# A change to a kernel

A Trainium2 kernel in Tile. Each change is traced through the code before it is run; then its result is given, and at the end why.

## The inputs

From the reference program:

~~~python
kernel_name = 'mk_gnn_preln_d1_gnn_r16_673c24'
~~~

The reference program's inputs, by name, type and shape:

~~~text
x: float32 [1024, 512]
src: int32 [16384]
dst: int32 [16384]
L0_gnn_cond: float32 [16, 256, 512]
L0_gnn_bn_w: float32 [512]
L0_gnn_bn_b: float32 [512]
L0_gnn_gcn_in_w: float32 [512, 512]
L0_gnn_gcn_in_b: float32 [512]
L0_gnn_gcn_out_w: float32 [512, 512]
L0_gnn_gcn_out_b: float32 [512]
L0_gnn_Wq: float32 [4, 512, 512]
L0_gnn_Wk: float32 [4, 512, 512]
L0_gnn_Wv: float32 [4, 512, 512]
L0_gnn_Wo: float32 [4, 512, 512]
L0_gnn_ln2_w: float32 [4, 512]
L0_gnn_ln2_b: float32 [4, 512]
L0_gnn_ln3_w: float32 [4, 512]
L0_gnn_ln3_b: float32 [4, 512]
L0_gnn_geglu_w: float32 [4, 512, 4096]
L0_gnn_geglu_b: float32 [4, 4096]
L0_gnn_ffo_w: float32 [4, 2048, 512]
L0_gnn_ffo_b: float32 [4, 512]
~~~

## The kernel

This version passes the check below. Parts that the changes do not touch are left out, as marked.

~~~python
from contextlib import ExitStack, contextmanager, nullcontext
import concourse.bass as bass
import concourse.tile as tile
from concourse import mybir
from concourse.masks import make_identity
from concourse._compat import with_exitstack
F32 = mybir.dt.float32
F16 = mybir.dt.float16
BF16 = mybir.dt.bfloat16
F32R = mybir.dt.float32r
I32 = mybir.dt.int32
AF = mybir.ActivationFunctionType
OP = mybir.AluOpType
AX = mybir.AxisListType
P = 128
EPS = 1e-5
RSQRT_SEED = float(0x5F3759DF)
TINY = 2.0 ** -12
# ... lines 19 to 46 left out
):
    nc = tc.nc
    N, D = x.shape
    E = src.shape[0]
    BS, M, DC = cond.shape
    L = Wq.shape[0]
    DFF = ffo_w.shape[1]
# ... lines 54 to 56 left out
    KC = D // P
    HP = H // 2
    ET = E // P
# ... lines 60 to 64 left out
    const = ctx.enter_context(tc.tile_pool(name="const", bufs=1))
# ... lines 66 to 68 left out
    rows = ctx.enter_context(tc.tile_pool(name="rows", bufs=1))
# ... lines 70 to 73 left out
    def waiting_for(ins, engine):
        traced = nc.cur_bb.bb.instructions
        n = len(traced)
        yield
        for i in traced[n:]:
            if i.engine == engine:
                tc.add_manual_dep(i, ins.ins.name, mybir.DependencyInfo(
                    mybir.DependencyClass.Sync, mybir.DependencyReason.DATA))
    def bank(name):
        return psum.tile([P, 512], F32, tag="bank", name=name)
    def t512(name, dtype=F32):
        return work.tile([P, 512], dtype, tag="t512", name=name)
# ... lines 86 to 136 left out
    def scaled(xts, mv, rstd, name, to=None):
# ... lines 138 to 157 left out
    gcols = const.tile([P, L * 2 * DFF // P], F32, name="gcols")
# ... lines 159 to 229 left out
    def multiply(to, left, right, cols_of, start, each=lambda ins: ins):
# ... lines 231 to 245 left out
    def begin(l, g, x, of, s1, behind=None):
# ... lines 247 to 255 left out
    gp = graph.enter_context(tc.tile_pool(name="graph", bufs=1))
# ... lines 257 to 297 left out
    high = gp.tile([ET, P], F32, name="high")
# ... lines 299 to 314 left out
    pc = bank("pc")
# ... lines 316 to 330 left out
    (_, load_act, load_pe, load_dve, _), (unsorted,) = nc.values_load_multi_w_load_instructions(total_out, min_val=0,
                                                                   max_val=2 * P)
# ... lines 333 to 380 left out
        for _ in project_steps(*args):
# ... lines 382 to 391 left out
    sums = slot("sums")
# ... lines 393 to 403 left out
        hot = gp.tile([P, P], BF16, tag="low", name=name, bufs=5)
# ... lines 405 to 410 left out
        nc.scalar.activation(off, off, AF.Relu, bias=1.0, scale=-1.0)
# ... lines 412 to 416 left out
    def count(t):
        if t % 8 == 0:
            lows.update(zip(range(t + 4, t + 8), low_hots(t + 4, 4)))
        low = lows.pop(t) if t in lows else low_hot(t, f"lo_{t}")
# ... lines 421 to 423 left out
        for j in touched(t):
            begun = j in acc
# ... lines 426 to 445 left out
    def count_any():
        pe = bank("edges_any")
        for i, of in enumerate((edges_f[:, 2, :], high)):
# ... lines 449 to 454 left out
        for quarter in range(4):
            of = [bank(f"ca_{quarter}_{s}") for s in range(4)]
            n0 = quarter * 2 * P
            for t in range(ET):
                low = low_hot(t, f"la_{quarter}_{t}")
# ... lines 460 to 509 left out
    begun = {"k0": begin(0, 0, "kT", of_k(blocks_of_w(raw_wk), conds[0, 0]), firsts[:, 0, :],
# ... lines 511 to 518 left out
        for _ in steps:
# ... lines 520 to 528 left out
    with waiting_for(rsqrt.first, mybir.EngineType.PE):
# ... lines 530 to 533 left out
    def aggregate(parts, name, emit):
        for ds in [(0, 1), *((d,) for d in range(2, NB))]:
            pa = [bank(f"agg_{name}_{d}") for d in ds]
            for s in range(NB):
                for d, to in zip(ds, pa):
                    for i, part in enumerate(parts):
# ... lines 540 to 544 left out
    def aggregate_turned(pa, counts, parts, sources, half, stop):
        for k in range(KC):
            for s in sources:
                for i, part in enumerate(parts):
# ... lines 549 to 553 left out
            yield k
    def add_left_turned(left, rows, pas):
        for d in range(NB):
            nc.sync.dma_start(left.rearrange("p a b -> p (a b)"), left_dram[d])
            c0 = d % 4 * P
            for k in range(KC):
# ... lines 560 to 565 left out
    parts_pool = graph.enter_context(tc.tile_pool(name="parts", bufs=NB))
    high_rows = [parts_pool.tile([P, 512], F32, tag="high", name=f"high_{nb}") for nb in range(NB)]
    parts_in = of_twelve_bits(high_rows), of_twelve_bits(rows_of("hs_low"))
    for nb in range(NB):
        own, hi = hs_in[nb], high_rows[nb]
        if nb == NB - 1:
            nc.scalar.mul(own, own, root[:, nb:nb + 1])
            nc.scalar.copy(parts_in[0][nb], own)
            last_low = nc.gpsimd.tensor_tensor(parts_in[1][nb], own, hi, OP.subtract)
        else:
            nc.scalar.mul(parts_in[0][nb], own, root[:, nb:nb + 1])
            nc.vector.scalar_tensor_tensor(parts_in[1][nb], own, root[:, nb:nb + 1], hi,
                                           OP.mult, OP.subtract)
    nc.gpsimd.tensor_copy(dinv, root)
    with tc.issue_after(last_low.ins):
        sum_cond(0, turned[0])
    def into_h(d, pa):
        nc.vector.scalar_tensor_tensor(h[d], pa, root[:, d:d + 1], h[d], OP.mult, OP.add)
    def acc_tile(name):
        return accs.tile([P, 512], F32, tag="acc", name=name)
    def norm(blocks, name):
        return dict(zip(blocks, normalised([h[nb] for nb in blocks], name)))
    def turn(xn, to_halves, c0, wcol, bcol, name, by=(0, 1)):
        pt = transposed(xn, name)
        for k in range(KC):
# ... lines 591 to 593 left out
            if by[k % 2]:
                nc.vector.tensor_scalar(to, of, w, b, OP.mult, OP.add)
            else:
                nc.scalar.activation(to, of, AF.Identity, bias=b, scale=w)
    def weight_sums(w, name):
        s = slots_of(2, name)
        blk = blocks_of_w(w)
        s1, s2, s4 = (halves_of(s[i // 2][:, i % 2, :]) for i in range(3))
        weight_sums.last = sums_of_a(nc.gpsimd, *blk, s1, s2, s4)
        weight_sums.spare = s[1][:, 1, :]
        return [blk[0], blk[1], s4, blk[3], s1, s2, blk[2]]
    def seven(name, product, c11, c12, c21, c22, s1=None, beside=lambda ins: None,
              late=lambda: None):
        b, c, d = (bank(f"{n}_{name}") for n in ("pb", "pc", "pd"))
        begun = s1 is not None
        if not begun:
            a = bank(f"pa_{name}")
            product(0, a, True)
            s1 = acc_tile(f"s1_{name}")
            nc.scalar.copy(s1, a)
        product(5, b, True)
        u2 = acc_tile(f"u2_{name}")
        nc.vector.tensor_tensor(u2, b, s1, OP.add)
        product(6, c, True)
        u3 = acc_tile(f"u3_{name}")
        nc.vector.tensor_tensor(u3, c, u2, OP.add)
        product(4, d, True)
        beside(nc.vector.tensor_tensor(c22, halves_of(d), halves_of(u3), OP.add))
        if not begun:
# ... lines 623 to 626 left out
        nc.vector.tensor_tensor(c21, halves_of(c), halves_of(u2), OP.add)
        product(2, d, False)
        return nc.vector.tensor_tensor(c12, halves_of(d), halves_of(u2), OP.add)
    def keys(l, g, wk, begun=None, *beside):
        kT, s1 = begun or (slots_of(2, f"kT_{l}_{g}"), None)
        return kT, seven(f"k_{l}_{g}", of_k(wk, conds[l, g]), *blocks_out(kT), s1, *beside)
    def values(l, g, wv, begun=None, **also):
        v, s1 = begun or (slots_of(2, f"v_{l}_{g}"), None)
# ... lines 635 to 641 left out
    def scores(l, g, qT, kT):
        c0 = (g % 4) * P
        probs = {}
        banks = [bank(f"sc_{l}_{g}_{u}") for u in range(4)]
        halves = (1, 0) if g and g % 2 == 0 else (0, 1)
        for c2 in halves:
            for a in range(2):
                for j in range(2):
                    pj = slice(j * DH, (j + 1) * DH)
                    for b in range(2):
                        with tc.issue_after(mix.last.ins) if g else nullcontext():
# ... lines 653 to 656 left out
        for u in (2 * c2 + j for c2 in halves for j in range(2)):
# ... lines 658 to 660 left out
            pr = t512(f"pr_{l}_{g}_{u}")
            pr3 = pr.rearrange("p (a m) -> p a m", a=2)
            tot = small.tile([P, 2], F32, tag="tot", name=f"tot_{l}_{g}_{u}")
            for a in range(2):
                nc.scalar.activation(pr3[:, a, :], ps3[:, a, :], AF.Exp,
                                     bias=nmax[:, a:a + 1], accum_out=tot[:, a:a + 1])
            inv = small.tile([P, 2], F32, tag="inv", name=f"inv_{l}_{g}_{u}")
            nc.vector.reciprocal(inv, tot)
            for a in range(2):
                scores.last = nc.vector.tensor_scalar(pr3[:, a, :], pr3[:, a, :], inv[:, a:a + 1],
                                                      None, OP.mult)
            probs[u] = pr
        return probs
    def mix(l, g, probs, v, between=lambda: None):
        oT = t512(f"oT_{l}_{g}")
        po = bank(f"po_{l}_{g}")
        def weigh(c2, pTs):
            for a in range(2):
                c = 2 * c2 + a
                for b in range(2):
                    for m in range(MB):
                        for j in range(2):
                            n0 = c * P + b * NPG
                            at = (a * MB + m) * P + b * NPG
                            mix.last = nc.tensor.matmul(
# ... lines 686 to 689 left out
        last = None
        for c2 in dict.fromkeys(u // 2 for u in probs):
            pTs = []
            for j in range(2):
                u = 2 * c2 + j
                pt = transposed(probs[u], f"pr_{l}_{g}_{u}")
                pT = t512(f"pT_{l}_{g}_{u}")
# ... lines 697 to 701 left out
            if last is not None:
                between()
                weigh(*last)
            last = (c2, pTs)
        weigh(*last)
        nc.vector.tensor_copy(oT, po)
        return oT
    def attn_out(l, g, oT, wo):
        pw = bank(f"pw_{l}_{g}")
# ... lines 711 to 714 left out
    def wo_sums(wo):
        b11, b12, b21, b22 = (wo[k][:, :, d * M:(d + 1) * M] for k in range(2) for d in range(2))
        sums = four_wide("wo_sums")
        t1, t2, t3, t4 = (halves_of(sums[:, i, :]) for i in range(4))
        for to, of, less in ((t1, b12, b11), (t3, b22, b12), (t2, b22, t1), (t4, b21, t2)):
            nc.gpsimd.tensor_tensor(to, of, less, OP.subtract)
        return [b11, b21, b22, t4, t1, t2, t3]
    def pair_sums(l, g, oTs):
# ... lines 723 to 725 left out
        s, more = acc_tile(f"os_{n}"), acc_tile(f"om_{n}")
        s1, s2, s4 = (halves_of(x) for x in (s[:, :M], s[:, M:], more[:, :M]))
        t.tensor_tensor(s1, a21, a22, OP.add)
        t.tensor_tensor(a21, a11, a21, OP.subtract)
        t.tensor_tensor(s2, s1, a11, OP.subtract)
        t.tensor_tensor(s4, a12, s2, OP.subtract)
        return [a11, a12, s4, a22, s1, s2, a21], more[:, M:], acc_tile(f"ou_{n}")
    def attn_out_pair(g, left, p1, kept, right, ab, cd, each=lambda ins: ins):
# ... lines 734 to 736 left out
        def product(i, to, start):
            multiply(to, left[i], right[i], [(0, P, 0, M)], start, each)
        u2, p7 = kept[:, :M], kept[:, M:]
# ... lines 740 to 743 left out
        yield
# ... lines 745 to 747 left out
        nc.vector.tensor_tensor(u2, b, p1, OP.add)
        t.tensor_tensor(p7, p7, u2, OP.add)
        t.tensor_tensor(h22, p7, h22, OP.add)
        yield
# ... lines 752 to 755 left out
        t.tensor_tensor(h21, u2, h21, OP.add)
        yield
        product(2, d, False)
        nc.vector.tensor_tensor(h12, d, h12, OP.add)
        t.tensor_tensor(h12, u2, h12, OP.add)
# ... lines 761 to 766 left out
        return load_w(ffo_w[l][r * D:(r + 1) * D, :], f"wff_{l}_{r}")
    def geglu_weights(l, r, wval, wgate):
        s = slots_of(3, f"ges_{l}_{r}")
        sums_of_a(nc.gpsimd, *wval, *wgate, *s)
        return order7([*wval, *wgate], *s)
    def out_weights(t, l, r, wff):
        s = slots_of(2, f"wffs_{l}_{r}")
        b11, b12, b21, b22 = (wff[k][:, :, d * M:(d + 1) * M] for k in range(2) for d in range(2))
        t1, t2, t4 = (halves_of(s[i // 2][:, i % 2, :]) for i in range(3))
        sums_of_b(t, b11, b12, b21, b22, t1, t2, t4)
        return [b11, b21, b22, t4, t1, t2, b12]
    class Quad:
        def __init__(self, l, r, c, left, right, f):
# ... lines 780 to 788 stand in the diff
            self.s1 = acc_tile(f"gs1_{self.n}")
            nc.scalar.copy(self.s1, self.a)
        def second(self):
            self.product(1, self.a, False)
# ... lines 793 to 821 stand in the diff
        sums_of_a(t, *blk, s1, s2, s4)
        return order7(blk, s1, s2, s4)
    def quarters(room):
        return [room[:, k, j * M:(j + 1) * M] for k in range(2) for j in range(2)]
    def inner_right(t, b11, b12, b21, b22, rooms):
        t1, t2, t3, t4 = rooms
        for to, of, less in ((t1, b12, b11), (t3, b22, b12), (t2, b22, t1), (t4, b21, t2)):
            t.tensor_tensor(to, of, less, OP.subtract)
        return [b11, b21, b22, t4, t1, t2, t3]
    INNER = (0, 5), (6, 4)
    def inner_lefts(left, rooms):
        return {i: inner_left(nc.gpsimd, left[i], *rooms[3 * n:3 * n + 3])
                for n, i in enumerate(INNER[0] + INNER[1])}
    def inner_right_of(i, right, rooms):
        return inner_right(nc.gpsimd, *quarters(right[i]), rooms)
    class InStep:
        def seven_of(self, two):
            a, b, c, d = (bank(f"{self.x}{y}_{self.n}_{two[0]}") for y in "abcd")
            w = self.w
            s1, u2 = self.sums(two)
            def product(k, to, start):
                for n, i in enumerate(two):
                    left, right = self.step(i, k)
                    tc.keep_in_program_order(
                        nc.tensor.matmul(to[:, n * M:(n + 1) * M], left, right,
                                         start=start and n == 0, stop=True, skip_group_check=True))
            def add(to, x, y):
                return nc.vector.tensor_tensor(to, halves_of(x), halves_of(y), OP.add)
# ... lines 850 to 852 left out
            add(halves_of(u2), b, s1)
            product(6, c, True)
            add(halves_of(s1), c, u2)
# ... lines 856 to 860 left out
            add(w[1][:, :, :M], c, u2)
            product(2, d, False)
            self.last = add(w[0][:, :, M:], d, u2)
            return (a, b, c, d), [[x[:, n, :] for x in w] for n in range(2)]
        def sums(self, two):
            return [acc_tile(f"{self.x}{y}_{self.n}_{two[0]}") for y in "su"]
        def run(self, meanwhile=lambda: None, beside=lambda *banks: iter(())):
# ... lines 868 to 874 left out
            others = beside(x, y)
            for q in (1, 0):
                self.product(1, 1 - q, a[1 - q])
                nc.vector.tensor_tensor(w5[q], c[q], w5[q], OP.add)
                nc.scalar.copy(d[q], w5[q])
                self.first(1 - q, a[1 - q])
                self.upper(q, d[q], w7[q])
                next(others, None)
            with tc.issue_after(self.last.ins):
                meanwhile()
            for q in range(2):
                self.product(3, q, c[q])
                self.lower(q, c[q], w7[q], a[q])
                next(others, None)
            for q in range(2):
# ... lines 890 to 907 stand in the diff
        pin(nc.gpsimd.tensor_tensor(s.bitcast(F32R), h, l, OP.subtract))
    def columns_of(t):
        return t.rearrange("p (b k c) -> p b k c", k=2, c=P)
    def flat(t):
        return t.rearrange("p a b -> p (a b)")
    class Chunk:
        def __init__(self, l, r, c):
            self.n, self.c = f"{l}_{r}_{c}", c
            self.cv = l * 2 * DFF // P + r * KC + c
            self.x = [flat(slot(f"gxa_{self.n}")), t512(f"gxb_{self.n}")]
            if c % 2 == 0:
                tag = ("row", "last")[c // 2]
                Chunk.room = rows.tile([P, D], F32, tag=tag, name=f"gy_{self.n}")
            self.last = columns_of(Chunk.room)[:, c % 2]
            for k, n in enumerate((2, 1)):
# ... lines 923 to 927 left out
            self.parts = [None, None]
        def sums(self):
            a, b = (columns_of(x) for x in self.x)
            for to, x, y, op in ((a[:, 3], a[:, 2], b[:, 1], OP.add),
                                 (a[:, 2], a[:, 0], a[:, 2], OP.subtract),
                                 (a[:, 1], a[:, 3], a[:, 0], OP.subtract),
                                 (self.last, b[:, 0], a[:, 1], OP.subtract)):
                pin(nc.gpsimd.tensor_tensor(to, x, y, op))
        def split(self, low):
            if low:
                to = [t512(f"g{n}b_{self.n}") for n in "hls"]
            else:
                to = [flat(slot(f"g{n}a_{self.n}")) for n in "hls"]
            split_left(self.x[low], *to)
            self.parts[low] = [columns_of(t.bitcast(F32R)) for t in to]
        def part(self, i, which):
            n = SPLIT.index(i)
            return self.parts[n // 4][which][:, n % 4]
        def multiply(self, i, which, to, start, stop):
            for k in range(2):
                pin(nc.tensor.matmul(to, self.part(i, which)[:, k, :],
                                     self.rights[i][which].bitcast(F32R)[:, k, :],
                                     start=start and k == 0, stop=stop and k == 1,
                                     skip_group_check=True))
        def begin(self, i):
            to = self.banks[i] = bank(f"g{i}_{self.n}")
# ... lines 954 to 956 left out
        def scale(self, i):
            to = self.begin(i)
            pin(nc.scalar.mul(to, to, 1.0 + TINY))
        def scale_onto(self, i, term):
            to = self.begin(i)
            pin(nc.vector.scalar_tensor_tensor(to, to, 1.0 + TINY, term, OP.mult, OP.add))
# ... lines 963 to 966 left out
        def gate(self, to, of):
            cg = self.cv + DFF // P
            pin(nc.scalar.activation(to, of, AF.Gelu, bias=gcols[:, cg:cg + 1]))
        def steps(self, sum_next, split_low):
            n, bias = self.n, gcols[:, self.cv:self.cv + 1]
            def add(to, x, y):
                pin(nc.vector.tensor_tensor(to, x, y, OP.add))
# ... lines 974 to 976 left out
            yield
            s1, u2, u3 = (acc_tile(f"g{x}_{n}") for x in ("s1", "u2", "u3"))
            pin(nc.scalar.copy(s1, self.end(0)))
            self.scale(6)
            yield
            add(u2, self.end(5), s1)
            yield
            sum_next()
            self.scale(4)
            add(u3, self.end(6), u2)
            self.scale_onto(1, s1)
            g1 = acc_tile(f"g1_{n}")
            d = self.end(4)
            add(g1, d, u3)
            self.gate(g1, g1)
            self.scale_onto(3, u3)
            split_low()
            yield
            a = self.end(1)
            yield
            g0 = acc_tile(f"g0_{n}")
            self.gate(g0, self.end(3))
            for k in range(2):
                pin(nc.tensor.matmul(d, self.last[:, k, :], self.rights[2][:, k, :], start=False,
                                     stop=k == 1, skip_group_check=True))
            f0, f1 = self.f.of(self.c)
            pin(nc.vector.scalar_tensor_tensor(f0, a, bias, g0, OP.add, OP.mult))
            add(d, d, u2)
            yield
            pin(nc.vector.scalar_tensor_tensor(f1, d, bias, g1, OP.add, OP.mult))
    class KeyPair(InStep):
        x = "k"
        def __init__(self, l, g, wk, lefts, rights, right):
            self.n, self.left, self.right = f"{l}_{g}", wk, right
            self.inner = lefts, rights
            self.w = slots_of(2, f"kw_{l}_{g}")
            self.kT = slots_of(4, f"kT_{l}_{g}")
            self.su = [acc_tile(f"k{y}_{self.n}") for y in "su"]
        def sums(self, two):
            return self.su
        def step(self, i, k):
            lefts, rights = self.inner
            return lefts[i][k], rights[i][k]
        def product(self, i, q, to):
            for k in range(2):
                for n, right in enumerate(self.right):
                    tc.keep_in_program_order(
                        nc.tensor.matmul(to[:, n * M:(n + 1) * M],
                                         self.left[i][:, k, q * P:(q + 1) * P],
                                         right[i][:, k, :], start=False, stop=k == 1,
                                         skip_group_check=True))
        def to(self, d, q, b):
            return self.kT[2 * d + q][:, :, b * M:(b + 1) * M]
        def of(self, n):
            return lambda c2, a: self.kT[2 * c2 + a][:, n, :]
# ... lines 1032 to 1041 left out
        of = conds[l, g], conds[l, g + 1]
        return {i: inner_right(nc.gpsimd, *(x[i][:, k, :] for k in range(2) for x in of), quarters(room))
                for i, room in zip(INNER[0] + INNER[1], rooms)}
    class Gated:
        def __init__(self, l, r):
            self.n, self.tiles, self.s = f"{l}_{r}", [], None
        def of(self, c):
            if c == len(self.tiles):
                self.tiles.append(slot(f"fT_{self.n}_{c}"))
            return [self.tiles[c][:, i, :] for i in range(2)]
        def sums(self, c, t=nc.vector, each=lambda ins: ins):
            if c < 2:
                a11, a21 = self.of(c)
                each(t.tensor_tensor(a21, a11, a21, OP.subtract))
                return
            if c == 2:
                self.s = slots_of(3, f"fs_{self.n}")
            (a11, a21), (a12, a22) = self.of(c - 2), self.of(c)
            s1, s2, s4 = (x[:, c % 2, :] for x in self.s)
            each(t.tensor_tensor(s2, a22, a21, OP.subtract))
            each(t.tensor_tensor(s1, s2, a11, OP.add))
            Gated.last = each(t.tensor_tensor(s4, a12, s2, OP.subtract))
        def left(self):
            blocks = [[self.of(2 * j + k)[i] for k in range(2)] for i in range(2) for j in range(2)]
            return order7(blocks, *([x[:, k, :] for k in range(2)] for x in self.s))
# ... lines 1067 to 1077 stand in the diff
        a, b, c, d = (bank(f"{x}_{n}") for x in ("fa", "fb", "fc", "fd"))
        h11, h12, h21, h22 = (hall[:, 4 * i + 2 * s:4 * i + 2 * s + 2, j * M:(j + 1) * M]
                              for i in range(2) for j in range(2))
        def product(i, to, start):
            for q in range(2):
                for k in range(2):
                    each(nc.tensor.matmul(to[:, q * M:(q + 1) * M],
                                          left[i][k][:, (2 * s + q) * P:(2 * s + q + 1) * P],
                                          right[i][:, k, :], start=start and q == 0 and k == 0,
                                          stop=q == 1 and k == 1, skip_group_check=True))
        def add(to, of):
            each(nc.vector.tensor_tensor(to, halves_of(of), to, OP.add))
        product(0, a, True)
        if r:
            each(nc.vector.tensor_tensor(u, a, u, OP.add))
# ... lines 1093 to 1099 left out
        each(nc.vector.tensor_tensor(u, b, u, OP.add))
# ... lines 1101 to 1111 left out
    class QueryQuad:
# ... lines 1113 to 1115 left out
        def product(self, i, to, start):
            multiply(to, self.left[i], self.right[i],
                     [(self.c * P, (self.c + 1) * P, 0, 512)], start)
        def first(self):
            self.a = bank(f"qa_{self.n}")
            self.product(0, self.a, True)
            self.s1 = acc_tile(f"qs1_{self.n}")
# ... lines 1123 to 1126 left out
        def rest(self):
            def add(to, of, term):
                nc.vector.tensor_tensor(to, of, term, OP.add)
            b, c, d = (bank(f"{x}_{self.n}") for x in ("qb", "qc", "qd"))
            u2, u3 = (acc_tile(f"{x}_{self.n}") for x in ("qu2", "qu3"))
            self.product(5, b, True)
            add(u2, b, self.s1)
            self.product(6, c, True)
            add(u3, c, u2)
            self.product(4, d, True)
            add(self.to[1][1], d, u3)
            self.product(3, c, False)
            add(self.to[1][0], c, u2)
            self.product(2, d, False)
            add(self.to[0][1], d, u2)
    class QueryPair(InStep):
# ... lines 1143 to 1148 left out
        def step(self, i, k):
            lefts, rights = self.inner
            return lefts[i][k], rights[i][k]
        def product(self, i, q, to):
            multiply(to, self.left[i], self.right[i], [(q * P, (q + 1) * P, 0, 512)], False,
                     tc.keep_in_program_order)
# ... lines 1155 to 1162 left out
    def queries(l, wq, lefts=None, summed=None):
        qT = [slots_of(2, f"qT_{l}_{i}") for i in range(2)]
        right = [lnT[0][0], lnT[0][1], lnT[1][1], lnS[2], lnS[0], lnS[1], lnT[1][0]]
        if lefts:
            rooms = [t512(f"qr_{l}_{i}") for i in range(8)]
            with waiting_for(summed, mybir.EngineType.Pool):
                rights = {i: inner_right_of(i, right, [x[:, j * M:(j + 1) * M]
                                                       for x in rooms[2 * n:2 * n + 2]
                                                       for j in range(2)])
                          for n, i in enumerate(INNER[0] + INNER[1])}
            QueryPair(l, wq, right, (lefts, rights), qT).run()
        else:
            quads = [QueryQuad(l, c, wq, right, qT) for c in range(2)]
            for q in quads:
                q.first()
            for q in quads:
                q.second()
            for q in quads:
                q.rest()
# ... lines 1182 to 1184 left out
        of = [lnT[i][k][:, :, c0:c0 + P] for k in range(2) for i in range(2)]
# ... lines 1186 to 1194 left out
    def scale_first(half, root):
# ... lines 1196 to 1198 left out
        scale_first.last = scaled.last
    def ready_first(l, blocks):
        xns.update(norm(blocks, f"ln2_{l}_{blocks[0]}"))
    def turn_first(l, blocks):
        for nb in blocks:
            xn, c0 = xns.pop(nb), nb % 4 * P
            turn(xn, lnT[nb // 4], c0, LN2W + l * KC, LN2B + l * KC, f"ln2_{l}_{nb}")
    nc.vector.tensor_scalar(cols[:, :2 * L * KC], cols[:, :2 * L * KC], DH ** -0.5, None, OP.mult)
# ... lines 1207 to 1216 left out
    def load_projections(l):
# ... lines 1218 to 1224 left out
        with waiting_for(Gated.last, mybir.EngineType.Pool):
            wq = weight_sums(wq, f"wqs_{l}")
        return wk, wv, (wq, weight_sums.spare), wo, ffb, spare
    def load_last():
        w = load_w(gcn_out_w, "w_out")
        pairs = slots_of(NB // 2, "base")
        for i, pair in enumerate(pairs):
            nc.sync.dma_start(pair, base_dram[2 * i:2 * i + 2].rearrange("n p d -> p n d"))
        again = [t.bitcast(F32R).rearrange("p a b -> p (a b)") for t in slots_of(NB, "ce")]
        for to, of in zip(again, c_dram):
            nc.gpsimd.dma_start(to, of.rearrange("p d n -> p (d n)"))
        nc.sync.dma_start(dinv_dram.rearrange("n p -> p n"), dinv)
        row = [t512(f"dinv_{half}") for half in range(2)]
# ... lines 1238 to 1244 left out
    with waiting_for(scale_first.last, mybir.EngineType.Pool):
# ... lines 1246 to 1249 left out
    with tc.issue_after(load_w.last.ins):
        for d in range(NB):
            nc.sync.dma_start(c_dram[:, :, d, :].rearrange("s p n -> p s n"), by_sources(C[d]))
    for l in range(L):
        wk, wv, wq, wo, ffb, spare = projections
        if l:
            lnS = slots_of(3, f"ln2S_{l}")
            kv_next = kv(l, 0, wk, wv, lambda _: ready_first(l, left_to_turn[2:]))
            with waiting_for(scaled.last, mybir.EngineType.Pool):
# ... lines 1259 to 1261 left out
                rooms.extend(t512(f"ql_{l}_{i}") for i in range(2))
# ... lines 1263 to 1270 left out
        else:
            lnS = slots_of(3, f"ln2S_{l}")
            roots = []
            def root_beside(ins):
                with tc.issue_after(ins.ins):
                    roots.append(deviations(mv_first[1], "ln2_0_4"))
            kT, last_key = keys(0, 0, wk, begun["k0"], root_beside)
            with tc.issue_after(last_key.ins):
                scale_first(1, *roots)
            turn_first(0, [0, 1, 2, 3])
            with waiting_for(scale_first.last, mybir.EngineType.Pool):
                wq = weight_sums(wq, "wqs_0")
            kv_next = kT, values(0, 0, wv, begun["v0"])
# ... lines 1284 to 1286 left out
            kT_1, last_key = keys(0, 1, wk, begun["k1"])
            with tc.issue_after(last_key.ins):
# ... lines 1289 to 1292 left out
            with tc.issue_after(summed.ins):
# ... lines 1294 to 1300 left out
        def ln3_norm(*blocks, behind=None):
            with tc.issue_after(behind.ins) if behind else nullcontext():
# ... lines 1303 to 1306 left out
        def ln3_turn(nb, by=(0, 1)):
            turn(xns.pop(nb), ln3T[nb // 4], nb % 4 * P, LN3W + l * KC, LN3B + l * KC,
# ... lines 1309 to 1315 left out
        if l == 0:
            nc.vector.tensor_tensor(x_shift, x_mean.rearrange(
                "p a (b c) -> p (a b) c", c=2)[:, :, 0], x_root, OP.mult)
            nc.vector.tensor_scalar(x_shift, x_shift, -1.0, None, OP.mult)
        fetched = {}
        def fetch_x(nb):
            fetched[nb] = acc_tile(f"x_again_{nb}"), acc_tile(f"bias_out_{nb}")
            nc.sync.dma_start(fetched[nb][0], x[nb * P:(nb + 1) * P, :])
            load_row(gcn_out_b, 0, "bias_out", fetched[nb][1])
        def base_of(nb):
            (xt, bias_out), xn = fetched.pop(nb), acc_tile(f"again_{nb}")
            nc.scalar.activation(xn, xt, AF.Relu, bias=x_shift[:, nb:nb + 1],
# ... lines 1328 to 1332 left out
        def scale_kept():
            root = deviations(mv_kept, f"ln3_{l}_0")
            less = small.tile([P, 4], F32, tag="less", name=f"less_{l}", bufs=1)
            nc.vector.scalar_tensor_tensor(
                less, mv_kept.rearrange("p (n c) -> p n c", c=2)[:, :, 0], -1.0, root,
                OP.mult, OP.mult)
            for nb in range(4):
                xns[nb] = t512(f"xn_ln3_{l}_{nb}")
                nc.scalar.activation(xns[nb], h[nb], AF.Identity, bias=less[:, nb:nb + 1],
# ... lines 1342 to 1345 left out
        for g in range(NG - 1):
# ... lines 1347 to 1358 left out
            if turn_two:
                with waiting_for(scores.last, mybir.EngineType.Pool):
# ... lines 1361 to 1363 left out
            if g % 2:
                with waiting_for(scores.last, mybir.EngineType.Pool):
                    key_rights = cond_rights(l, g + 1)
                def kept_moments(ins):
                    if g > 1:
                        with tc.issue_after(ins.ins):
                            moments_into(mv_kept[:, 2 * (g - 3):2 * (g - 1)], [h[g - 3], h[g - 2]],
                                         f"ln3_{l}_{g - 3}")
                vs[g + 1] = values(l, g + 1, wv, beside=kept_moments)
            elif g:
                turned = range(g) if g == NG - 2 else []
                if turned:
                    with waiting_for(scores.last, mybir.EngineType.Pool):
                        left = geglu_weights(l, 0, *raw)
                vs[g + 1] = values(l, g + 1, wv, late=lambda: [ln3_turn(nb) for nb in turned])
            else:
                kT, vs[1] = kT_1, values(l, 1, wv)
                kTs[1] = whole(kT)
                if l:
                    with waiting_for(scores.last, mybir.EngineType.Pool):
                        wo7 = wo_sums(wo)
            if not g:
                spare.append(rows.tile([P, D], F32, tag="last", name=f"spare_{l}"))
# ... lines 1387 to 1400 left out
            if g % 2:
# ... lines 1402 to 1406 left out
                pair.run(scale_kept if g == NG - 3 else lambda: None,
                         lambda *banks: attn_out_pair(g - 1, *blocks, wo7, *banks,
                                                      tc.keep_in_program_order))
# ... lines 1410 to 1415 left out
        f, quads = quads_of(l, 0, left, right)
        probs = scores(l, g, qT, kT)
        attn_out(l, g - 1, oT, wo)
        quads[0].first()
        quads[1].first()
        oT = mix(l, g, probs, v, quads[2].first)
# ... lines 1422 to 1424 left out
        quads[3].first()
        quads[0].second()
        ln3_turn(g - 1, (0, 0))
        ln3_sums(nc.vector, g - 1)
        quads[1].second()
        ln3_turn(g, (1, 1))
        summed = ln3_sums(nc.vector, g)
        with tc.issue_after(summed.ins):
            for nb in range(NB):
                add_bias(nb)
        quads[2].second()
        quads[3].second()
        last = l == L - 1
        lnT = None
        kept = [t512(f"kept_{l}_{i}") for i in range(2)]
        raw_out = load_out(l, 0)
        more = [slot(f"gr_{l}_{i}") for i in range(2 * len(SPLIT) - 2)]
        wide = four_wide(f"gr_{l}")
        more.extend(wide[:, 2 * i:2 * i + 2, :] for i in range(2))
        begun = {i: (right[i], *more[2 * n:2 * n + 2]) for n, i in enumerate(SPLIT)}
# ... lines 1445 to 1459 stand in the diff
            if chunks:
                ready.append(Chunk(l, *chunks.pop(0)))
        def sum_chunk(n):
            if n < len(ready):
                ready[n].sums()
        def split(n, low):
            if n < len(ready):
# ... lines 1467 to 1479 stand in the diff
        raw_out = load_out(l, 1)
        def split_next(n):
            split(n, False)
            load()
        before = None
        for r in range(1, R):
            for c in range(KC):
                chunk = ready.pop(0)
                flow = chunk.steps(lambda: sum_chunk(1), lambda: split(0, True))
                chunk.f = f if c else Gated(l, r)
# ... lines 1490 to 1501 stand in the diff
                if r > 1 and c < 2:
                    split_next(1)
                    ffn_out(l, r - 1, c, kept_f.left(), wff, kept, pin)
                    if c == 1:
                        raw_out = load_out(l, r)
                if c == (KC - 1 if r + 1 < R else KC - 2):
                    wff = out_weights(nc.gpsimd, l, r, raw_out)
        for _ in range(3):
            next(before, None)
        f.sums(KC - 1, nc.vector, pin)
        fT = f.left()
        if last:
            w_out, base, again, dinv_row = load_last()
            with waiting_for(Gated.last, mybir.EngineType.Pool):
                w_out = out_weights(nc.gpsimd, L, 0, w_out)
            ffn_out(l, R - 1, 0, fT, wff, kept)
        else:
            lnT = [slots_of(2, f"ln2T_{l + 1}_{i}") for i in range(2)]
            projections = load_projections(l + 1)
            ffn_out(l, R - 1, 0, fT, wff, kept)
            ready_first(l + 1, [0, 1, 4, 5])
            ffn_out(l, R - 1, 1, fT, wff, kept)
# ... lines 1524 to 1528 left out
    def into_parts(nb):
        nc.scalar.mul(parts_out[0][nb], h[nb], dinv[:, nb:nb + 1])
        nc.vector.scalar_tensor_tensor(parts_out[1][nb], h[nb], dinv[:, nb:nb + 1],
                                       hs_out[0][nb], OP.mult, OP.subtract)
    for nb in (0, 1, 4, 5):
        into_parts(nb)
    ffn_out(L - 1, R - 1, 1, fT, wff, kept)
# ... lines 1536 to 1538 left out
    for half in range(2):
        pas.append([bank(f"agg_out_{half}_{k}") for k in range(KC)])
        for _ in aggregate_turned(pas[half], again, parts_out, (0, 1, 4, 5), half, False):
            pass
# ... lines 1543 to 1546 left out
    s1, s2, s3, s4 = slots_of(4, "as")
    def scale(half, k):
        nc.vector.tensor_tensor(aT[half][k // 2][:, k % 2, :], pas[half][k], dinv_row[half], OP.mult)
# ... lines 1550 to 1553 left out
    for k in aggregate_turned(pas[1], again, parts_out, (6, 7, 2, 3), 1, True):
        scale(1, k)
        sum_up(*((s3, a11, a21, OP.subtract) if k < 2 else (s1, a21, a22, OP.add)), k % 2)
    for sums in (s2, s1, a11), (s4, a12, s2):
        for i in range(2):
            sum_up(*sums, OP.subtract, i)
    class Rows:
        def __init__(self, p):
            self.p, self.at = p, slice(p * P, (p + 1) * P)
            self.x = bank(f"px_{p}")
            self.base = base[p], base[p + 4]
            self.w = acc_tile(f"pw_{p}")
        def product(self, i, to, start):
            left = (a11, a12, s4, a22, s1, s2, s3)[i]
            multiply(to, left[:, :, self.at], w_out[i], [(0, P, 0, M)], start)
        def add(self, row, at, of, engine=nc.vector):
            at = self.base[row][:, at]
            engine.tensor_tensor(at, of, at, OP.add)
# ... lines 1572 to 1579 left out
        def shared(self):
            self.y = bank(f"py_{self.p}")
            self.product(5, self.y[:, M:], True)
            u2 = self.w[:, M:]
            nc.vector.tensor_tensor(u2, self.y[:, M:], self.w[:, :M], OP.add)
            for row, j in ((1, 1), (1, 0), (0, 1)):
                self.add(row, slice(j * M, (j + 1) * M), u2, nc.gpsimd)
# ... lines 1587 to 1605 left out
    for two in every[:2], every[2:]:
        for step in Rows.shared, Rows.third, Rows.fourth, Rows.lower, Rows.upper:
            for x in two:
                step(x)
# ... lines 1610 to 1616 left out
def kernel(**inputs):
# ... lines 1618 to 1620 left out
    from concourse import mybir as _mybir
    from concourse.bass_utils import run_bass_kernel_spmd as _run
# ... lines 1623 to 1640 left out
~~~

## The check

Each version is built for the chip and then run in the instruction-level simulator with its race detector on. The run must end, and the outputs must be finite and agree with the reference within bounds. A version can fail by a data race, a semaphore race, a deadlock, NaN or inf, wrong values, a read of memory that it has not written, or a refusal by the build. The simulator fills memory that was never written with NaN and refuses most reads of bytes that still belong to an earlier tile. Tile gives a tile its slot at its first write; tiles of one tag take their slots in the order in which the code first writes them, while other ready work may be reordered; a deadlock over slots is found when the kernel is built.

## Change 1, to the kernel above

~~~diff
--- before.py
+++ after.py
@@ -780,9 +780,9 @@
             self.n, self.c, self.f = f"{l}_{r}_{c}", c, f
             self.cv = l * 2 * DFF // P + r * KC + c
             self.left, self.right = left, right
-        def product(self, i, to, start):
+        def product(self, i, to, start, each=lambda ins: ins):
             multiply(to, self.left[i], self.right[i],
-                     [(self.c * P, (self.c + 1) * P, 0, 512)], start)
+                     [(self.c * P, (self.c + 1) * P, 0, 512)], start, each)
         def first(self):
             self.a = bank(f"ga_{self.n}")
             self.product(0, self.a, True)
@@ -793,29 +793,33 @@
         def gate(self, pre, name):
             cg = self.cv + DFF // P
             nc.scalar.activation(pre, pre, AF.Gelu, bias=gcols[:, cg:cg + 1])
-        def rest(self):
-            n, c, bias = self.n, self.c, gcols[:, self.cv:self.cv + 1]
-            pb, pc, pd = (bank(f"{x}_{n}") for x in ("gb", "gc", "gd"))
-            self.product(5, pb, True)
-            u2 = acc_tile(f"gu2_{n}")
-            nc.vector.tensor_tensor(u2, pb, self.s1, OP.add)
-            self.product(6, pc, True)
-            u3 = acc_tile(f"gu3_{n}")
-            nc.vector.tensor_tensor(u3, pc, u2, OP.add)
-            self.product(4, pd, True)
-            g1 = t512(f"g1_{n}")
-            nc.vector.tensor_tensor(g1, pd, u3, OP.add)
+        def rest(self, fill):
+            n, bias = self.n, gcols[:, self.cv:self.cv + 1]
+            b, c, d = (bank(f"{x}_{n}") for x in ("gb", "gc", "gd"))
+            u2, u3 = (acc_tile(f"g{x}_{n}") for x in ("u2", "u3"))
+            g0, g1 = (t512(f"{x}_{n}") for x in ("g0", "g1"))
+            f0, f1 = self.f.of(self.c)
+            def add(to, x, y):
+                self.last = pin(nc.vector.tensor_tensor(to, x, y, OP.add))
+            self.product(5, b, True, pin)
+            add(u2, b, self.s1)
+            fill()
+            self.product(6, c, True, pin)
+            add(u3, c, u2)
+            fill()
+            self.product(4, d, True, pin)
+            add(g1, d, u3)
             self.gate(g1, n)
-            self.product(3, pc, False)
-            g0 = t512(f"g0_{n}")
-            nc.vector.tensor_tensor(g0, pc, u2, OP.add)
+            fill()
+            self.product(3, c, False, pin)
+            add(g0, c, u2)
             self.gate(g0, n)
-            self.product(2, pd, False)
-            v1 = acc_tile(f"gv1_{n}")
-            nc.vector.scalar_tensor_tensor(v1, pd, bias, u2, OP.add, OP.add)
-            f0, f1 = self.f.of(c)
-            nc.vector.tensor_tensor(f1, v1, g1, OP.mult)
-            return lambda: nc.vector.scalar_tensor_tensor(f0, self.a, bias, g0, OP.add, OP.mult)
+            fill()
+            self.product(2, d, False, pin)
+            add(d, d, u2)
+            pin(nc.vector.scalar_tensor_tensor(f0, self.a, bias, g0, OP.add, OP.mult))
+            pin(nc.vector.scalar_tensor_tensor(f1, d, bias, g1, OP.add, OP.mult))
+            fill()
     def inner_left(t, x, s1, s2, s4):
         n = x.shape[-1] // 2
         blk = [x[:, k, m * n:(m + 1) * n] for m in range(2) for k in range(2)]
@@ -890,18 +894,21 @@
                 self.product(2, q, d[q])
                 self.final(q, d[q])
     SPLIT = (0, 5, 6, 4, 1, 3)
+    pin = tc.keep_in_program_order
     def begin_right(name, x, h, s):
         nc.scalar.mul(h.bitcast(F32R), x, INWARD / TINY)
         for k in range(2):
             more = t512(f"{name}_{k}")
             nc.scalar.mul(more, h[:, k, :], 1.0 + TINY)
-            nc.vector.scalar_tensor_tensor(s.bitcast(F32R)[:, k, :], x[:, k, :], 1.0 / TINY, more,
-                                           OP.mult, OP.subtract)
-    def finish_right(name, x, h, s):
+            yield
+            pin(nc.vector.scalar_tensor_tensor(s.bitcast(F32R)[:, k, :], x[:, k, :], 1.0 / TINY,
+                                               more, OP.mult, OP.subtract))
+    def finish_right(name, x, h):
         low = slot(name)
-        nc.vector.scalar_tensor_tensor(low.bitcast(F32R), x, 1.0 / TINY, h, OP.mult, OP.subtract)
-        return h, low, s
-    pin = tc.keep_in_program_order
+        for k in range(2):
+            yield low
+            pin(nc.vector.scalar_tensor_tensor(low.bitcast(F32R)[:, k, :], x[:, k, :], 1.0 / TINY,
+                                               h[:, k, :], OP.mult, OP.subtract))
     def split_left(x, h, l, s):
         pin(nc.scalar.mul(h.bitcast(F32R), x, INWARD * TINY))
         pin(nc.vector.scalar_tensor_tensor(l.bitcast(F32R), h, -1.0 / TINY, x, OP.mult, OP.add))
@@ -1067,11 +1074,6 @@
     def quads_of(l, r, left, right):
         f = Gated(l, r)
         return f, [Quad(l, r, c, left, right, f) for c in range(KC)]
-    def geglu(quads, f, beside):
-        for c, q in enumerate(quads):
-            q.last = q.rest()()
-            beside(c)
-            f.sums(c)
     def ffn_out(l, r, s, left, right, kept, each=lambda ins: ins):
         n = f"{l}_{r}_{s}"
         u = kept[s]
@@ -1445,15 +1447,29 @@
         Chunk.rights = {2: right[2]}
         def finish_rights(*of):
             for i in of:
-                Chunk.rights[i] = finish_right(f"gl_{l}_{i}", *begun[i])
-        def parts_beside(c):
-            with tc.issue_after(quads[c].last.ins):
-                for i in SPLIT[2 * c:2 * c + 2]:
-                    begin_right(f"gt_{l}_{i}", *begun[i])
-                if c == 2:
-                    finish_rights(0, 1)
-        wff = out_weights(nc.gpsimd, l, 0, raw_out)
-        geglu(quads, f, parts_beside)
+                x, high, mid = begun[i]
+                flow = finish_right(f"gl_{l}_{i}", x, high)
+                Chunk.rights[i] = high, next(flow), mid
+                yield
+                for _ in flow:
+                    yield
+        def all_parts():
+            for i in (0, 1, 5, 6, 4, 3):
+                yield from begin_right(f"gt_{l}_{i}", *begun[i])
+                if i < 2:
+                    yield from finish_rights(i)
+        parts = all_parts()
+        next(parts)
+        def fill():
+            next(parts, None)
+        for c, q in enumerate(quads):
+            q.rest(fill)
+            if c == 0:
+                with waiting_for(q.last, mybir.EngineType.Pool):
+                    wff = out_weights(nc.gpsimd, l, 0, raw_out)
+            f.sums(c, nc.gpsimd if c < 3 else nc.vector, pin)
+        for _ in parts:
+            pass
         chunks = [(r, c) for r in range(1, R) for c in range(KC)]
         ready = []
         def load():
@@ -1467,13 +1483,15 @@
                 ready[n].split(low)
         load()
         sum_chunk(0)
-        finish_rights(5, 6)
+        for _ in finish_rights(5, 6):
+            pass
         ffn_out(l, 0, 0, f.left(), wff, kept, pin)
         split(0, False)
         split(0, True)
         load()
         sum_chunk(1)
-        finish_rights(4, 3)
+        for _ in finish_rights(4, 3):
+            pass
         ffn_out(l, 0, 1, f.left(), wff, kept, pin)
         split(1, False)
         load()
@@ -1490,12 +1508,14 @@
                 next(flow)
                 if c > 2 or r == 1 and c or r > 1 and c == 0:
                     split_next(0)
-                for _ in range(3):
+                for step in range(3):
                     if before:
                         next(before, None)
+                        if step == 2 and c == 0:
+                            f.sums(KC - 1, nc.vector, pin)
                     next(flow)
-                if before:
-                    f.sums((c - 1) % KC, nc.vector, pin)
+                if c:
+                    f.sums(c - 1, nc.vector, pin)
                 before = flow
                 if c == 0:
                     kept_f, f = f, chunk.f
~~~

### Trace

1. The hunks in order.
 - Quad.product gains `each` and hands it to `multiply`.
 - Quad.rest takes `fill`. Its matmuls and vector ops become pinned, acc tile v1 goes, and bank d is updated in place. `self.last` is the last `add`.
 - begin_right and finish_right become generators. The low half is written per k, and `pin` is defined earlier.
 - geglu is removed.
 - The call site gets `all_parts` and `fill`. `out_weights` moves to after quad 0, under `waiting_for`, and the first three sums go to GpSimd.
 - `finish_rights(5, 6)` and `(4, 3)` are driven by loops.
 - In the chunk loop, the place of `f.sums` moves.
 - Tags touched: bank, acc, t512, slot, and that of the `four_wide` tile.

2. Names. `rest` rebinds `b, c, d` to banks; is the chunk index still read under c? No: `self.f.of(self.c)` and `self.product` use `self.c`, and `bias` is sliced by `self.cv`. `pin` is a closure variable assigned before any quad's `rest` runs. `self.last = pin(...)` needs a returned instruction; `Gated.last = each(...)` is already used that way with pin, then read as `ins.ins` by `waiting_for`. `multiply(to, left, right, cols_of, start, each=...)` takes the sixth argument positionally. The only printed call of geglu went with it.

3. Values in Quad.rest. Old: v1 = (pd + bias) + u2 and f1 = v1·g1. New: `add(d, d, u2)`, then (d + bias)·g1. These are equal up to rounding. f0 = (a + bias)·g0 is unchanged. Does any matmul accumulate into d after the VectorE write? `self.product(2, d, False, pin)` stands before `add(d, d, u2)` and nothing on PE follows it for that tile, so the written bits play no part. Each VectorE instruction has one PSUM input (d, or a, or b, or c) with an SBUF partner. The output d is fp32 in PSUM, a 4-byte dtype, as the Trainium skill's PSUM page requires of a VectorE write.

4. Middle reads of banks. `add(u3, c, u2)` reads c, then product 3 accumulates into it, and `add(g0, c, u2)` reads again. PE against DVE on one bank is ordered by tile dependencies. The first product into c has start True, the second False, with no other group in that bank.

5. The generator by hand. `next(parts)`: h for i=0 and more_0 are written, then it yields. Fill 1: s[0], then more_1. Fill 2: s[1], then finish_rights(0) calls `next(flow)`, obtains low with no write, and stores `high, next(flow), mid`. Fill 3: low[0]. Fill 4: low[1], then h for i=1 and its more_0. So i=0 and i=1 have 4 yields each and the other four have 2 each, 16 in all. There are 1 + 5·4 = 21 nexts, so the generator ends inside quad 3; the trailing `for _ in parts: pass` covers any remainder.

6. Is each half of low written before a Chunk reads it? For i=0, 1 both halves come within parts. For 5, 6 and 4, 3 the `for _ in finish_rights(...): pass` loops exhaust the inner flow: the first next yields at k=0, the second writes k=0 and yields at k=1, and the third writes k=1 and stops. Had the generator merely been called, nothing would be written; the loops prevent this. The tuple order (h, low, s) is kept as `high, low, mid`, matching `self.rights[i][which]`.

7. Order over begun. SPLIT's index n still fixes which `more` pair belongs to i; `all_parts` changes only the walk to 0, 1, 5, 6, 4, 3. finish reads `x = right[i]` and high, and neither has another writer in the printed lines.

8. Slots. Could the new first-write order run out? Before, by the time fT_3 was written, the set was wffs 2, fT 0 to 2, fs 3, the ten gr slots, gl 2. Now it is the same set in another order: gl_0 before fT_0, wffs after it, all gr begun by quad 3's first fill. The peak before fT_3 is not larger, and no tile now needs a slot freed only by later code. The slot count itself is in left-out lines, but the comparison does not need it.

9. The t512 tag. Live at once: at most one or two `more`, g1, g0. kept is first written only in ffn_out. In the layers after the first, `queries` already keeps eight rooms of that tag together, well above this. For acc, v1 leaves, so pressure falls. Banks: four a plus b, c, d make 7 of 8, as before; quad 1's c and d use banks released by quad 0's earlier instructions.

10. Can the pins cycle? VectorE pinned order is u2, s[k] or low[k], u3, and so on. Each s[k] needs a `more` that ScalarE writes from h, emitted one fill earlier, depending on nothing later. PE pinned products depend on left, right and banks freed by earlier vector ops. All edges run backward in code order.

11. The moved out_weights. Its Pool instructions wait for quad 0's `add(d, d, u2)`, emitted before them, and that add needs nothing from wff. raw_out is loaded earlier, and wff's first reader is `ffn_out(l, 0, 0, ...)`, after the loop. The next `load_out(l, 1)` still follows.

12. f.sums on GpSimd for c = 0, 1, 2: operands are fT and fs, SBUF tiles, so GpSimd's lack of PSUM access does not matter. Sum 2 creates fs and writes index 0; sum 3 on VectorE writes index 1. f.left() reads after both.

13. The chunk loop. A flow has six printed yields, so seven nexts finish it: 1 + 3 in its own iteration, 3 as `before`. At r=1, c=0 before is None and the inner `if before` skips; `if c` is false. At c=1, three nexts finish chunk 0, then sums(0) uses the new f, already swapped in. At r=2, c=0, step 2's `next(before)` emits f1 of chunk 3, then `f.sums(KC - 1)` runs while f is still the old object. The swap and `kept_f.left()` come afterwards. Each c gets exactly one sum; the tail after the loops adds the last. Left-out lines inside `steps` could hold no further yield without breaking the unchanged three-next tail.

14. Weighing. The riskiest new access is the deferred write of low beside its early entry in Chunk.rights; `for _ in finish_rights(5, 6): pass` and the drain of parts close it. The next risk is a slot or pin cycle, for which all traced dependencies run backward. No fault was found, so a pass is expected, with residual risk in unseen pool sizes.

Verdict before the run: it passes the check (chance of passing: 83 in 100).

### Result

The version passed the check. It also gave the right result on a Trainium2 chip.

## Why change 1 passed

A near version read memory that it had not written, or went out of bounds:

~~~text
RuntimeError: Attempt to read data for sbuf tensor gr_0_8_17918 (id: 5448) accessed memory that's potentially conflicting with
  - kT_0_6_3_17215 (line 87, id: 5308)
~~~

From that version to this one:

~~~diff
--- before.py
+++ after.py
@@ -1455,8 +1455,8 @@
                     yield
         def all_parts():
-            for i in SPLIT:
+            for i in (0, 1, 5, 6, 4, 3):
                 yield from begin_right(f"gt_{l}_{i}", *begun[i])
-                if i == 5:
-                    yield from finish_rights(0, 1)
+                if i < 2:
+                    yield from finish_rights(i)
         parts = all_parts()
         next(parts)
~~~

The easiest place to break is the read of a high half before anything writes it. `finish_right` reads `h[:, k, :]`, and that tile's only printed writer is `nc.scalar.mul(h.bitcast(F32R), x, INWARD / TINY)` in `begin_right`. In this version each i runs `yield from begin_right(...)` and only then, under `if i < 2:`, `yield from finish_rights(i)`, so each of these two high halves is written before the finish that reads it. Parts 5, 6, 4, 3 are finished after the walk is drained by `for _ in parts:`.

The near version walked `SPLIT`, which is (0, 5, 6, 4, 1, 3), and at `i == 5` ran `finish_rights(0, 1)`. Only parts 0 and 5 had begun then. Part 1 sits at n = 4 in `SPLIT`, and `begun` gives it `more[8]` and `more[9]`, so its high half is `gr_0_8`, the tile that the message names. Read before its first write, its bytes still belonged to `kT_0_6_3`.

The deciding rule, that most reads of bytes still held by an earlier tile are refused, comes from the check's description, and the message shows that this read is one of them. The kernel before this change kept the order by waiting for `c == 2`, when `SPLIT[4:6]` had begun part 1. What the near version would do on a chip is not run.

The trace in hindsight. The forecast was right. Step 5 decides it: its hand run puts "h for i=1" in fill 4, before any finish of part 1. Its counts hold: 4 + 4 + 2·4 = 16 yields, 1 + 5·4 = 21 nexts, the generator ending in quad 3's first fill. Step 13's six yields and seven nexts hold too.

Step 7 asks only about other writers of high, not whether it is written before the read, and step 14 ranks the low half as riskiest; the near run shows the high half was the exposed one. Steps 8 and 9 rest partly on pool sizes left out. The pass settles the slot and pin-cycle doubts for the build and the simulator; the chip run gave the right result.

To carry over. When work is split into generators that are interleaved with other steps, list for each index which generator first writes each tile and check that it runs before every generator reading that tile, using the walk's real order rather than the index order.
